# A change to a kernel

A Trainium2 kernel in raw Bass. Each change is traced through the code before it is run; then its result is given, and at the end why.

## The inputs

From the reference program:

~~~python
kernel_name = 'mk_lm_tower_d4_tok_ids512_r4_46eee4'
~~~

The reference program's inputs, by name, type and shape:

~~~text
x: int32 [2, 1024]
L0_tok_feature_table: float32 [121, 37]
L0_tok_special_embed: float32 [4, 128]
L0_tok_W1: float32 [37, 64]
L0_tok_b1: float32 [64]
L0_tok_W2: float32 [64, 128]
L0_tok_b2: float32 [128]
L0_attn_Wq: float32 [128, 128]
L0_attn_bq: float32 [128]
L0_attn_Wk: float32 [128, 128]
L0_attn_bk: float32 [128]
L0_attn_Wv: float32 [128, 128]
L0_attn_bv: float32 [128]
L0_ffn_fc1_w: float32 [512, 128]
L0_ffn_fc1_b: float32 [512]
L0_ffn_fc2_w: float32 [64, 512]
L0_ffn_fc2_b: float32 [64]
L1_attn_w_attn: float32 [128, 1544]
L1_attn_w_proj: float32 [512, 128]
L1_ffn_ln_g: float32 [128]
L1_ffn_ln_b: float32 [128]
L1_ffn_w_r: float32 [8, 128]
L1_ffn_b_r: float32 [8]
L1_ffn_W1: float32 [8, 128, 512]
L1_ffn_b1: float32 [8, 512]
L1_ffn_W2: float32 [8, 512, 128]
L1_ffn_b2: float32 [8, 128]
L2_attn_w_qkv: float32 [384, 128]
L2_attn_w_proj: float32 [128, 128]
L2_attn_b_proj: float32 [128]
L2_ffn_pos_w: float32 [128, 1, 3]
L2_ffn_pos_b: float32 [128]
L2_ffn_qkv_w: float32 [384, 128]
L2_ffn_qkv_b: float32 [384]
L2_ffn_wo_w: float32 [128, 128]
L2_ffn_wo_b: float32 [128]
L3_attn_Lambda_re: float32 [64]
L3_attn_Lambda_im: float32 [64]
L3_attn_B: float32 [64, 128, 2]
L3_attn_C: float32 [128, 64, 2]
L3_attn_D: float32 [128]
L3_attn_log_step: float32 [64]
L3_ffn_gate_w: float32 [128, 16]
L3_ffn_gate_b: float32 [16]
L3_ffn_shared_w1: float32 [128, 192]
L3_ffn_shared_b1: float32 [192]
L3_ffn_shared_w2: float32 [96, 128]
L3_ffn_shared_b2: float32 [128]
L3_ffn_shared_act: float32 [5]
L3_ffn_expert_w1: float32 [16, 128, 192]
L3_ffn_expert_b1: float32 [16, 192]
L3_ffn_expert_w2: float32 [16, 96, 128]
L3_ffn_expert_b2: float32 [16, 128]
L3_ffn_expert_act: float32 [16, 5]
~~~

## The kernel

This version passes the check below. Parts that the changes do not touch are left out, as marked.

~~~python
from contextlib import ExitStack
import numpy as np
import concourse.bass as bass
from concourse import mybir
F32 = mybir.dt.float32
I32 = mybir.dt.int32
ACT = mybir.ActivationFunctionType
ALU = mybir.AluOpType
AX = mybir.AxisListType
P = 128
D = 128
B = 2
# ... lines 13 to 15 left out
CH = S // P
VOC = 121
# ... lines 18 to 21 left out
    def sem(name):
        m.signals.append(nc.alloc_semaphore(prefix + name))
        return m.signals[-1]
# ... lines 25 to 35 left out
RET_H, RET_D = 8, 64
CONST_COLS = {"ident": 128, "interp": 128, "pairmean": 128, "one": 128, "sel8": 8 * 128, "ropecos": S, "ropesin": S,
              "expand": 256, "pid": 1, "lower8": 64, "lower16": 256}
def constants():
    out = {}
    out["ident"] = np.eye(P, dtype=np.float32)
# ... lines 42 to 67 left out
def layernorm(nc, m, name, src, dst, dstT, gain=None, shift=None):
    with ExitStack() as ctx:
# ... lines 70 to 72 left out
        sem = signals(nc, m, f"{name}_")
# ... lines 74 to 104 left out
        def _(pe):
            for t in range(TILES):
                pe.wait_ge(normed, t + 1)
                ins = pe.transpose(ps[:, t // 4, (t % 4) * P:(t % 4 + 1) * P], dst[:, t, :], m.ident)
# ... lines 109 to 111 left out
        def _(act):
            for g in range(TILES // 4):
                act.wait_ge(turned, g + 1)
                out = dstT[:, g * BANK:(g + 1) * BANK]
                if gain is None:
                    act.activation(out, ps[:, g, :], ACT.Copy)
                else:
                    act.activation(out, ps[:, g, :], ACT.Identity, bias=shift, scale=gain)
def load_stage(nc, m, w):
    with ExitStack() as ctx:
        def raw(name, shape, dt=F32):
            return ctx.enter_context(nc.sbuf_tensor(f"raw_{name}", shape, dt))
        sem = signals(nc, m, "")
# ... lines 125 to 172 left out
        def _(act):
            for dst, src in act_loads:
                act.dma_start(dst, src, allow_slow_non_contiguous=True).then_inc(w_turn, 16)
            for i, (_, dst) in enumerate(jobs):
                act.wait_ge(turned, i + 1)
                r, c = dst.shape
                act.activation(dst, ps[0:r, i % 8, 0:c], ACT.Copy).then_inc(copied, 1)
        @block.tensor
        def _(pe):
            pe.wait_ge(w_first, 16 * len(sp_loads))
            for i, (src, dst) in enumerate(jobs):
# ... lines 184 to 188 left out
                pe.transpose(ps[0:r, i % 8, 0:c], src, m.ident[0:c, 0:c]).then_inc(turned, 1)
def stage_l0_tables(nc, m, w):
    with ExitStack() as ctx:
        def sb(name, shape, dt=F32):
            return ctx.enter_context(nc.sbuf_tensor(f"l0_{name}", shape, dt))
        sem = signals(nc, m, "l0_")
# ... lines 195 to 202 left out
        rden = sb("rden", [VOC, B])
# ... lines 204 to 217 left out
        def _(pe):
            pe.transpose(ps_a[0:37, 0:VOC], m.feat[:, :], m.ident[0:VOC, 0:VOC]).then_inc(pe_step, 1)
# ... lines 220 to 226 left out
            pe.transpose(ps_e[:, 0:VOC], emb_n[:, :], m.ident[0:VOC, 0:VOC]).then_inc(pe_step, 1)
# ... lines 228 to 238 left out
            for b in range(B):
                pe.wait_ge(act_step, 8 + b)
                pe.transpose(ps_f[0:VOC, b * VOC:(b + 1) * VOC], prob[:, b, :], m.ident[0:VOC, 0:VOC]).then_inc(pe_step, 1)
# ... lines 242 to 246 left out
        def _(act):
            act.wait_ge(pe_step, 1)
            act.activation(featT[:, :], ps_a[0:37, 0:VOC], ACT.Copy).then_inc(act_step, 1)
            act.wait_ge(pe_step, 2)
            act.activation(m.w1f[:, :], ps_f[:, :], ACT.Copy).then_inc(act_step, 1)
# ... lines 252 to 256 left out
            act.activation(emb_nT[:, :], ps_e[:, 0:VOC], ACT.Copy).then_inc(act_step, 1)
# ... lines 258 to 266 left out
            act.activation(probT[:, :, :].rearrange("p b v -> p (b v)"), ps_f[0:VOC, 0:B * VOC], ACT.Copy).then_inc(act_step, 1)
# ... lines 268 to 288 left out
        def _(dve):
# ... lines 290 to 312 left out
            for b in range(B):
                ins = dve.tensor_scalar(diag[:, b, :], m.ident[0:VOC, 0:VOC], absent[:, b:b + 1], None, ALU.mult)
# ... lines 315 to 324 left out
            for b in range(B):
                att = ps_a[0:VOC, b * 256:b * 256 + D + 1]
                dve.wait_ge(pe_step, 14)
                link(dve.reciprocal(rden[:, b:b + 1], att[:, D:D + 1]))
                link(dve.scalar_tensor_tensor(h1[:, b, :], att[:, 0:D], rden[:, b:b + 1], emb[:, :], ALU.mult, ALU.add))
# ... lines 330 to 334 left out
def stage_l0_ffn(nc, m, w):
    NP = N // 2
    with ExitStack() as ctx:
        def sb(name, shape, dt=F32):
            return ctx.enter_context(nc.sbuf_tensor(f"l0f_{name}", shape, dt))
        sem = signals(nc, m, "l0f_")
# ... lines 341 to 347 left out
        ps_o = ctx.enter_context(nc.psum_tensor("l0f_ps_o", [P, 2, BANK], F32))
# ... lines 349 to 353 left out
        def _(pe):
# ... lines 355 to 375 left out
            for t in range(TILES):
# ... lines 377 to 380 left out
                out = ps_o[:, g % 2, (t % 4) * P:(t % 4 + 1) * P]
# ... lines 382 to 386 left out
        def _(act):
            for b in range(B):
                act.wait_ge(pairs_summed, b + 1)
                act.activation(sT[:, b * BANK:(b + 1) * BANK], ps_s[:, b, :], ACT.Copy).then_inc(pairs_copied, 1)
# ... lines 391 to 396 left out
        def _(dve):
# ... lines 398 to 405 left out
            for g in range(TILES // 4):
                dve.wait_ge(out_ready, g + 1)
                dve.tensor_copy(m.h[:, 4 * g:4 * g + 4, :], ps_o[:, g % 2, :].rearrange("p (t d) -> p t d", t=4)).then_inc(out_done, 1)
# ... lines 409 to 414 left out
        def sb(name, shape, dt=F32):
            return ctx.enter_context(nc.sbuf_tensor(f"l1_{name}", shape, dt))
# ... lines 417 to 426 left out
def l1_gates(nc, m, r):
    with ExitStack() as ctx:
        def sb(name, shape, dt=F32):
            return ctx.enter_context(nc.sbuf_tensor(f"l1g_{name}", shape, dt))
        sem = signals(nc, m, "l1g_")
# ... lines 432 to 441 left out
        def _(pe):
# ... lines 443 to 453 left out
            for t in range(TILES):
                ins = pe.transpose(ps_l[:, 0, t * RET_H:(t + 1) * RET_H], r.LT[:, t * P:(t + 1) * P], m.ident[0:RET_H, 0:RET_H])
# ... lines 456 to 468 left out
        def _(act):
# ... lines 470 to 473 left out
            for t in range(TILES):
                act.wait_ge(v_ready, t + 1)
                act.activation(r.v[:, t, :, 0:RET_D], ps_v[:, t % 2, :].rearrange("p (h d) -> p h d", h=RET_H), ACT.Copy)\
# ... lines 477 to 483 left out
        def _(dve):
# ... lines 485 to 496 left out
            link(dve.reciprocal(w1[:, :], w1[:, :]))
# ... lines 498 to 519 left out
def l1_heads(nc, m, r):
# ... lines 521 to 524 left out
    with ExitStack() as ctx:
        def sb(name, shape, dt=F32):
            return ctx.enter_context(nc.sbuf_tensor(f"l1h_{name}", shape, dt))
        sem = signals(nc, m, "l1h_")
# ... lines 529 to 535 left out
        rden = sb("rden", [P, CH, RET_H])
# ... lines 537 to 558 left out
        def _(pe):
            pe.wait_ge(m.s_wproj1, 16)
            with pe.Fori(0, B) as b:
                def rope(hp):
                    for n in range(4):
                        job, kind, half = 4 * hp + n, n // 2, n % 2
                        cols = slice(kind * HD + hp * P, kind * HD + (hp + 1) * P)
                        x = m.xnT[:, bass.ds(b * S + half * BANK, BANK)]
# ... lines 567 to 570 left out
                def scores(h):
# ... lines 572 to 574 left out
                    pe.nop(nofuse=True)
                    for half in range(2):
                        ins = pe.matmul(wide[:, slot, half * BANK:(half + 1) * BANK], m.sel8[0:8, h * P:(h + 1) * P],
                                        r.LT[:, bass.ds(b * S + half * BANK, BANK)], start=True, stop=True)
# ... lines 579 to 599 left out
                def values(h):
                    pe.wait_ge(diag_ready, b * RET_H + h + 1)
                    pe.wait_ge(off_squared, b * 7 * RET_H + 7 * (h + 1))
                    for g in range(4):
                        y = yps[:, (4 * h + g) % 2, :]
                        pe.wait_ge(y_used, b * YJOBS + max(4 * h + g - 1, 0))
                        for e in range(2):
                            i = 2 * g + e
                            for j in range(i):
                                block_at = OFF[j] + (i - j - 1) * P
                                pe.matmul(y[:, e * 130:e * 130 + 65], sq[:, h % 2, block_at:block_at + P],
                                          r.v[:, bass.ds(b * CH + j, 1), h, :].rearrange("p a d -> p (a d)"), start=(j == 0), stop=(j == i - 1))
                            ins = pe.matmul(y[:, e * 130 + 65:e * 130 + 130], sqd[:, h % 2, i * P:(i + 1) * P],
                                            r.v[:, bass.ds(b * CH + i, 1), h, :].rearrange("p a d -> p (a d)"), start=True, stop=True)
# ... lines 614 to 616 left out
                for g in range(CH // 2):
# ... lines 618 to 621 left out
                    for e in range(2):
                        for c in range(4):
                            ins = pe.transpose(wide[:, slot, e * BANK + c * P:e * BANK + (c + 1) * P],
                                               yn[:, 2 * g + e, c * P:(c + 1) * P], m.ident)
# ... lines 626 to 635 left out
        def _(dve):
            with dve.Fori(0, B) as b:
# ... lines 638 to 646 left out
                def scores(h):
# ... lines 648 to 650 left out
                    dve.tensor_tensor(decay[:, h % 2, :].rearrange("p (i t) -> p i t", i=CH),
                                      wide[:, job % 2, :].rearrange("p (i t) -> p i t", i=CH),
                                      r.Lcol[:, bass.ds(b * CH, CH), h].unsqueeze(2).broadcast_to([P, CH, P]),
                                      ALU.subtract).then_inc(gap_ready, 1)
                    dve.wait_ge(gap_ready, b * RET_H + h + 1)
                    dve.sem_inc(wide_free[job % 2], 1)
                    dve.wait_ge(y_filled, b * YJOBS + 4 * max(h - 1, 0))
                    for j in range(CH - 1):
# ... lines 659 to 661 left out
                        dve.tensor_tensor(sq[:, h % 2, OFF[j]:OFF[j] + width].rearrange("p (i t) -> p i t", t=P),
                                          wide[:, job % 2, 0:width].rearrange("p (i t) -> p i t", t=P),
                                          r.keyfade[:, bass.ds(b, 1), j, j + 1:CH, h].rearrange("p a i -> p (a i)").unsqueeze(2)
                                          .broadcast_to([P, CH - 1 - j, P]), ALU.mult).then_inc(scaled, 1)
                        dve.wait_ge(scaled, b * 7 * RET_H + 7 * h + j + 1)
                        dve.sem_inc(wide_free[job % 2], 1)
# ... lines 668 to 670 left out
                def values(h):
                    for g in range(4):
                        y = yps[:, (4 * h + g) % 2, 0:260].rearrange("p (e k d) -> p e k d", e=2, k=2)
                        dve.wait_ge(y_filled, b * YJOBS + 4 * h + g + 1)
                        fade = r.fade[:, bass.ds(b * CH + 2 * g, 2), h]
# ... lines 676 to 690 left out
                dve.tensor_scalar(rden[:, :, :], yraw[:, :, :, RET_D], 1e-6, None, ALU.max).then_inc(norm_step, 1)
                dve.wait_ge(norm_step, b * 3 + 1)
                dve.reciprocal(rden[:, :, :], rden[:, :, :]).then_inc(norm_step, 1)
                dve.wait_ge(norm_step, b * 3 + 2)
                for i in range(CH):
                    ins = dve.tensor_tensor(yn[:, i, :].rearrange("p (h d) -> p h d", h=RET_H), yraw[:, i, :, 0:RET_D],
                                            rden[:, i, :].unsqueeze(2).broadcast_to([P, RET_H, RET_D]), ALU.mult)
                ins.then_inc(norm_step, 1)
                for g in range(CH // 2):
                    yjob = 4 * RET_H + g
                    dve.wait_ge(y_filled, b * YJOBS + yjob + 1)
                    hh = m.h[:, bass.ds(b * CH + 2 * g, 2), :]
                    dve.tensor_tensor(hh, hh, yps[:, yjob % 2, 0:2 * P].rearrange("p (e d) -> p e d", e=2), ALU.add).then_inc(y_used, 1)
        @block.scalar
        def _(act):
            with act.Fori(0, B) as b:
                def scores(h):
# ... lines 708 to 714 left out
                    act.sem_inc(wide_free[job % 2], 1)
# ... lines 716 to 722 left out
                for g in range(CH // 2):
# ... lines 724 to 726 left out
                    act.activation(yT[:, g % 2, :, :].rearrange("p e n -> p (e n)"), wide[:, job % 2, :], ACT.Copy).then_inc(yT_ready, 1)
                    act.wait_ge(yT_ready, b * 4 + g + 1)
                    act.sem_inc(wide_free[job % 2], 1)
        @block.gpsimd
        def _(pool):
            with pool.Fori(0, B) as b:
# ... lines 733 to 740 left out
                def scores(h):
                    pool.wait_ge(exp_ready, b * RET_H + h + 1)
                    pool.nop(nofuse=True)
# ... lines 744 to 749 left out
def router(nc, m, r, name, E, wrT, lower, extra):
    G = E + extra
    with ExitStack() as ctx:
        def sb(x, shape, dt=F32):
            return ctx.enter_context(nc.sbuf_tensor(f"{name}_{x}", shape, dt))
        sem = signals(nc, m, f"{name}_")
# ... lines 756 to 770 left out
        def _(pe):
# ... lines 772 to 778 left out
            for t in range(TILES):
                ins = pe.transpose(ps_g[0:G, t // 4, (t % 4) * P:(t % 4 + 1) * P], r.gates[:, t, :], m.ident)
# ... lines 781 to 792 left out
        def _(act):
            act.wait_ge(dve_step, 4)
            act.activation(r.gates[:, :, 0:E], lg[:, :, :], ACT.Exp).then_inc(exps, 1)
            for g in range(4):
                act.wait_ge(turned, g + 1)
                act.activation(gT[:, g * BANK:(g + 1) * BANK], ps_g[0:G, g, :], ACT.Copy).then_inc(copied, 1)
        @block.vector
        def _(dve):
# ... lines 801 to 823 left out
            link(dve.reciprocal(mx[:, :], mx[:, :]))
# ... lines 825 to 833 left out
def l1_experts(nc, m, r):
    E, UNITS = 8, 8
    with ExitStack() as ctx:
        def sb(name, shape, dt=F32):
            return ctx.enter_context(nc.sbuf_tensor(f"l1e_{name}", shape, dt))
        sem = signals(nc, m, "l1e_")
# ... lines 840 to 848 left out
        def _(sp):
            with sp.Fori(0, E // 2) as it:
                for k in range(2):
                    e = it * 2 + k
                    sp.wait_ge(down_ready, it * UNITS)
                    sp.dma_start(w1[:, k, :], r.W1_dram[bass.ds(e, 1), :, :].rearrange("e p f -> p (e f)")).then_inc(slot_in[k], 16)
                    sp.dma_start(w2[:, k, :, :], r.W2_dram[bass.ds(e, 1), :, :].rearrange("e (c p) d -> p (e c) d", p=P)).then_inc(slot_in[k], 16)
                    sp.dma_start(b1[:, k, :], r.b1_dram[bass.ds(e, 1), :].rearrange("e (c p) -> p (e c)", p=P),
# ... lines 857 to 892 left out
        def _(dve):
            with dve.Fori(0, E // 2) as it:
                for u in range(UNITS):
                    k, g = u // 4, u % 4
                    dve.wait_ge(down_ready, it * UNITS + u + 1)
                    for t in range(4):
                        hh = m.h[:, 4 * g + t, :]
                        ins = dve.scalar_tensor_tensor(hh, ps_d[:, u % 2, t * P:(t + 1) * P],
                                                       r.gates[:, 4 * g + t, bass.ds(it * 2 + k, 1)], hh, ALU.mult, ALU.add)
# ... lines 902 to 905 left out
        def sb(name, shape, dt=F32):
            return ctx.enter_context(nc.sbuf_tensor(f"l1f_{name}", shape, dt))
# ... lines 908 to 931 left out
def stage_l2_attn(nc, m, w):
    H, HW, ROLL, WIN = 8, 16, 32, 64
    with ExitStack() as ctx:
        def sb(name, shape, dt=F32):
            return ctx.enter_context(nc.sbuf_tensor(f"l2_{name}", shape, dt))
        sem = signals(nc, m, "l2_")
# ... lines 938 to 958 left out
        ps_o = ctx.enter_context(nc.psum_tensor("l2_ps_o", [P, BANK], F32))
        qkv_ready, qkv_in, qk_ready = (sem(x) for x in ("qkv_ready", "qkv_in", "qk_ready"))
        dve_step, exps, o_ready, o_turned, oT_in, moved, yT_in, out_ready, out_used = (
            sem(x) for x in ("dve_step", "exps", "o_ready", "o_turned", "oT_in", "moved", "yT_in", "out_ready", "out_used"))
# ... lines 963 to 965 left out
        def _(pe):
            pe.wait_ge(const_in, 32)
            for b in range(B):
                for g in range(2 * b, 2 * b + 2):
# ... lines 970 to 977 left out
                    pe.wait_ge(o_ready, g + 1)
                    if g >= 1:
                        pe.wait_ge(oT_in, g)
                    for t in range(4):
                        ins = pe.transpose(ps_t[:, t * P:(t + 1) * P], o[:, t, :], m.ident)
# ... lines 983 to 991 left out
                for g in range(2 * b, 2 * b + 2):
                    if g >= 1:
                        pe.wait_ge(out_used, g)
                    for t in range(4):
                        n = (4 * g + t) % CH
                        pe.matmul(ps_o[:, t * P:(t + 1) * P], yT[:, n * P:(n + 1) * P], m.wproj2[:, :], start=True, stop=False)
                        ins = pe.matmul(ps_o[:, t * P:(t + 1) * P], m.one[0:1, :], b_proj[:, :], start=False, stop=True)
                    ins.then_inc(out_ready, 1)
        @block.scalar
        def _(act):
            act.activation(prime[:, :], m.pid, ACT.Exp, scale=-1.0)
            with act.Fori(0, B) as b:
                for half in range(2):
                    g = b * 2 + half
                    act.wait_ge(qkv_ready, g + 1)
                    act.wait_ge(o_ready, g)
                    act.activation(qkv[:, :, :], ps_q[:, :, 0:3 * D], ACT.Copy).then_inc(qkv_in, 1)
# ... lines 1009 to 1012 left out
                    if half == 0:
                        act.activation(oT[:, S - ROLL:S], ps_t[:, 0:ROLL], ACT.Copy)
                        act.activation(oT[:, 0:BANK - ROLL], ps_t[:, ROLL:BANK], ACT.Copy).then_inc(oT_in, 1)
                    else:
                        act.activation(oT[:, BANK - ROLL:S - ROLL], ps_t[:, :], ACT.Copy).then_inc(oT_in, 1)
# ... lines 1018 to 1021 left out
                for h in range(H):
                    act.activation(to[:, 0:15, h, :], of[:, h // 2, h % 2, 0:15, :], ACT.Copy)
                for half in range(2):
                    place = (to[:, 15, 0:4, :] if half == 0 else yT[:, 0:ROLL].rearrange("p (h r) -> p h r", r=8))
                    ins = act.activation(place.rearrange("p (q a) r -> p q a r", a=2), of[:, 2 * half:2 * half + 2, :, 15, :], ACT.Copy)
# ... lines 1027 to 1037 left out
        def _(dve):
            with dve.Fori(0, B) as b:
                for half in range(2):
# ... lines 1041 to 1056 left out
                    link(dve.reciprocal(mx1, mx1))
# ... lines 1058 to 1064 left out
                    dve.sem_inc(o_ready, 1)
                for half in range(2):
                    g = b * 2 + half
                    dve.wait_ge(out_ready, g + 1)
                    hh = m.h[:, bass.ds(g * 4, 4), :]
                    dve.tensor_tensor(hh, hh, ps_o[:, :].rearrange("p (t d) -> p t d", t=4), ALU.add).then_inc(out_used, 1)
TOPK = 16
TH, TW = 8, 16
def stage_l2_ffn(nc, m, w):
    layernorm(nc, m, "ln_l2f", m.h, m.xn, m.xnT)
    with ExitStack() as ctx:
        def sb(name, shape, dt=F32):
            return ctx.enter_context(nc.sbuf_tensor(f"t_{name}", shape, dt))
        r = Core()
        r.xc = sb("xc", [P, N])
        r.v = sb("v", [P, TILES, TH, TW + 1])
        r.wpad = sb("wpad", [P, 2, 2, P])
        r.bpad = sb("bpad", [P, 2, 2])
        r.wo_b = sb("wo_b", [1, D])
        topk_prepare(nc, m, r, w)
        topk_attend(nc, m, r)
def topk_prepare(nc, m, r, w):
    with ExitStack() as ctx:
        def sb(name, shape, dt=F32):
            return ctx.enter_context(nc.sbuf_tensor(f"tp_{name}", shape, dt))
        sem = signals(nc, m, "tp_")
        posw, posb, qkvb = sb("posw", [P, 3]), sb("posb", [P, 1]), sb("qkvb", [1, 3 * D])
        brow = sb("brow", [1, 2, 2, P])
        ps_v = ctx.enter_context(nc.psum_tensor("tp_ps_v", [P, 2, BANK], F32))
        ps_b = ctx.enter_context(nc.psum_tensor("tp_ps_b", [P, BANK], F32))
        loaded, dve_step, pool_step, v_ready, v_done, b_ready = (
            sem(x) for x in ("loaded", "dve_step", "pool_step", "v_ready", "v_done", "b_ready"))
        block = ctx.enter_context(nc.Block())
        @block.sync
        def _(sp):
            sp.dma_start(posw[:, :], w["L2_ffn_pos_w"].rearrange("d a k -> d (a k)")).then_inc(loaded, 16)
            sp.dma_start(posb[:, :], col(w["L2_ffn_pos_b"]), allow_slow_non_contiguous=True).then_inc(loaded, 16)
            sp.dma_start(qkvb[:, :], row(w["L2_ffn_qkv_b"])).then_inc(loaded, 16)
            sp.dma_start(r.wo_b[:, :], row(w["L2_ffn_wo_b"])).then_inc(loaded, 16)
            sp.wait_ge(loaded, 64)
        @block.gpsimd
        def _(pool):
            pool.memset(r.v[:, :, :, TW:TW + 1], 1.0)
            pool.memset(r.wpad[:, :, :, :], 0.0).then_inc(pool_step, 1)
            pool.memset(brow[:, :, :, :], 0.0).then_inc(pool_step, 1)
            pool.wait_ge(loaded, 64)
            pool.wait_ge(pool_step, 2)
            for kind in range(2):
                pool.tensor_copy(r.wpad[:, kind, :, :].rearrange("p g (h x) -> p (g h) x", x=32)[:, :, 0:TW],
                                 m.wqkv3[:, kind, :].rearrange("p (gh d) -> p gh d", d=TW)).then_inc(pool_step, 1)
                pool.tensor_copy(brow[:, kind, :, :].rearrange("p g (h x) -> p (g h) x", x=32)[:, :, 0:TW],
                                 qkvb[:, kind * D:(kind + 1) * D].rearrange("p (gh d) -> p gh d", d=TW)).then_inc(pool_step, 1)
        @block.tensor
        def _(pe):
            pe.wait_ge(pool_step, 6)
            for n in range(4):
                ins = pe.matmul(ps_b[:, n:n + 1], brow[0:1, n // 2, n % 2, :], m.one[0:1, 0:1], start=True, stop=True)
            ins.then_inc(b_ready, 1)
            pe.wait_ge(dve_step, 6)
            for t in range(TILES):
                if t >= 2:
                    pe.wait_ge(v_done, t - 1)
                pe.matmul(ps_v[:, t % 2, 0:D], r.xc[:, t * P:(t + 1) * P], m.wqkv3[:, 2, :], start=True, stop=False)
                pe.matmul(ps_v[:, t % 2, 0:D], m.one[0:1, :], qkvb[:, 2 * D:3 * D], start=False, stop=True).then_inc(v_ready, 1)
        @block.scalar
        def _(act):
            for t in range(TILES):
                act.wait_ge(v_ready, t + 1)
                act.activation(r.v[:, t, :, 0:TW], ps_v[:, t % 2, 0:D].rearrange("p (h d) -> p h d", h=TH), ACT.Copy).then_inc(v_done, 1)
        @block.vector
        def _(dve):
            steps = [0]
            def link(ins):
                steps[0] += 1
                ins.then_inc(dve_step, 1)
                dve.wait_ge(dve_step, steps[0])
            dve.wait_ge(loaded, 64)
            mid = posw[:, 1:2]
            link(dve.tensor_scalar(mid, mid, 1.0, None, ALU.add))
            link(dve.tensor_scalar(r.xc[:, :], m.xnT[:, :], mid, posb[:, 0:1], ALU.mult, ALU.add))
            for b in range(B):
                a, z = b * S, (b + 1) * S
                link(dve.scalar_tensor_tensor(r.xc[:, a + 1:z], m.xnT[:, a:z - 1], posw[:, 0:1], r.xc[:, a + 1:z], ALU.mult, ALU.add))
                link(dve.scalar_tensor_tensor(r.xc[:, a:z - 1], m.xnT[:, a + 1:z], posw[:, 2:3], r.xc[:, a:z - 1], ALU.mult, ALU.add))
            dve.wait_ge(b_ready, 1)
            dve.tensor_copy(r.bpad[:, :, :].rearrange("p a b -> p (a b)"), ps_b[:, 0:4])
def topk_attend(nc, m, r):
    SC = float(D) ** -0.5
    PAIR, FIRST, AHEAD = 2 * TH, 5, 3
    KEPT = 4
    nc.disable_value_cache = True
    with ExitStack() as ctx:
        def sb(name, shape, dt=F32):
# ... lines 1158 to 1177 stand in the diff
        PAIRS = CH // 2
        def sequence(eng, b, step):
            def place(tp):
                return eng.snap(b * (PAIRS * PAIR) + tp * PAIR), eng.snap(b * CH + tp * 2), tp * (2 * P)
            item0, tile0, query0 = place(0)
            for i in range(FIRST):
                step(item0, tile0, query0, i, False)
            with eng.Fori(0, PAIRS - 1) as tp:
                item0, tile0, query0 = place(tp)
                for i in range(FIRST, PAIR + FIRST):
                    step(item0, tile0, query0, i, False)
            item0, tile0, query0 = place(PAIRS - 1)
            for i in range(FIRST, PAIR + FIRST):
                step(item0, tile0, query0, i, True)
        @block.tensor
        def _(pe):
            with pe.Fori(0, B) as b:
                def logits(item0, tile0, i):
                    h, odd, n = i % TH, (i // TH) % 2, item0 + i
                    grp, a = h // 4, 32 * (h % 4)
                    if h == 0:
                        pe.wait_ge(q_in, tile0 + (i // TH + 1))
                    pe.wait_ge(s_free, n + 1)
                    for half in range(2):
                        ins = pe.matmul(ps_s[:, i % 2, half * BANK:(half + 1) * BANK], qs[a:a + TW, odd, grp, :],
                                        kT[a:a + TW, grp, half * BANK:(half + 1) * BANK], start=True, stop=True)
                    ins.then_inc(s_ready, 1)
                def step(item0, tile0, query0, i, last):
                    h, n = i % TH, item0 + i
                    if i < PAIR or not last:
                        pe.wait_ge(kept, n + (KEPT + 1))
                        for j in range(CH):
                            ins = pe.transpose(ps_t[:, j * P:(j + 1) * P], ex[:, i % 4, j * P:(j + 1) * P], m.ident)
# ... lines 1211 to 1220 stand in the diff
                        pe.wait_ge(oT_in, tile + 1)
                        pe.matmul(ps_p[:, 0:P], oT[:, :], m.wo[:, :], start=True, stop=False)
                        pe.matmul(ps_p[:, 0:P], m.one[0:1, :], r.wo_b[:, :], start=False, stop=True).then_inc(out_ready, 1)
# ... lines 1224 to 1233 stand in the diff
                for n in range(8):
                    kind, grp, half = n // 4, (n // 2) % 2, n % 2
                    pe.wait_ge(proj_done, b * 8 + (n + 1))
# ... lines 1237 to 1242 stand in the diff
        @block.scalar
        def _(act):
            def query(tile_rel, query0):
                k = tile_rel % 2
                act.activation(qs[:, k, :, :], qT[:, :, bass.ds(query0 + tile_rel * P, P)], ACT.Copy).then_inc(q_in, 1)
            def all_exp(item0, i):
                act.wait_ge(first_out, item0 + (i + 1))
                act.nop(nofuse=True)
                act.activation(ex[:, i % 4, :], ps_s[:, i % 2, :], ACT.Exp, bias=ntop[:, i % 4:i % 4 + 1], scale=SC).then_inc(s_free, 1)
            def turn(item0, i):
                act.wait_ge(turned, item0 + (i + 1))
                act.activation(exT[:, i % 2, :, :].rearrange("p j q -> p (j q)"), ps_t[:, :], ACT.Copy).then_inc(exT_in, 1)
            def step(item0, tile0, query0, i, last):
                h, n = i % TH, item0 + i
                if i < PAIR or not last:
                    act.wait_ge(left_ready, n + 1)
                    act.activation(left[:, i % 4, :], left[:, i % 4, :], ACT.Exp, bias=ntop[:, i % 4:i % 4 + 1], scale=SC).then_inc(left_exp, 1)
                if 1 <= i <= PAIR or (i > PAIR and not last):
                    turn(item0, i - 1)
                if i + 1 < PAIR or not last:
# ... lines 1263 to 1274 stand in the diff
                    act.wait_ge(proj_ready, b * 8 + n + 1)
                    act.nop(nofuse=True)
# ... lines 1277 to 1282 stand in the diff
                sequence(act, b, step)
        @block.gpsimd
        def _(pool):
            def step(item0, tile0, query0, i, last):
                if i < PAIR or not last:
                    pool.wait_ge(left_exp, item0 + (i + 1))
                    pool.tensor_tensor(ex[:, i % 4, :], ex[:, i % 4, :], left[:, i % 4, :], ALU.subtract).then_inc(kept, 1)
            pool.sem_inc(kept, KEPT)
            with pool.Fori(0, B) as b:
                sequence(pool, b, step)
        @block.vector
        def _(dve):
            def step(item0, tile0, query0, i, last):
                h, n, k = i % TH, item0 + i, i % 2
                logits, rest = ps_s[:, k, :], left[:, i % 4, :]
                if i < PAIR or not last:
                    dve.wait_ge(s_ready, n + 1)
                    dve.nop(nofuse=True)
                    dve.max(top[:, k, 0, :], logits).then_inc(dve_step, 1)
                    dve.wait_ge(dve_step, n * 3 + 1)
                    dve.tensor_scalar(ntop[:, i % 4:i % 4 + 1], top[:, k, 0, 0:1], -SC, None, ALU.mult)
                    dve.wait_ge(kept, n + 1)
                    dve.nop(nofuse=True)
                    dve.match_replace(rest, top[:, k, 0, :], logits, -BIG).then_inc(first_out, 1)
                    dve.wait_ge(first_out, n + 1)
                    dve.nop(nofuse=True)
                    dve.max(top[:, k, 1, :], rest).then_inc(dve_step, 1)
                    dve.wait_ge(dve_step, n * 3 + 2)
# ... lines 1311 to 1330 stand in the diff
def stage_l3_attn(nc, m, w):
    ST = 64
    with ExitStack() as ctx:
        def sb(name, shape, dt=F32):
            return ctx.enter_context(nc.sbuf_tensor(f"l3_{name}", shape, dt))
        r = Core()
        r.B, r.C, r.D = sb("B", [ST, D, 2]), sb("C", [P, ST, 2]), sb("D", [P, 1])
        r.par = sb("par", [P, 3])
        r.w1, r.w2, r.v1, r.v2, r.dd = (sb(x, [P, P]) for x in ("w1", "w2", "v1", "v2", "dd"))
        r.cos, r.sin, r.fade = sb("cos", [P, S]), sb("sin", [P, S]), sb("fade", [P, 1])
        r.par_in = signals(nc, m, "l3_")("par_in")
        with nc.Block() as block:
            @block.sync
            def _(sp):
                for half in range(2):
                    for i, name in enumerate(("Lambda_re", "Lambda_im", "log_step")):
                        sp.dma_start(r.par[half * ST:(half + 1) * ST, i:i + 1], col(w["L3_attn_" + name]),
                                     allow_slow_non_contiguous=True).then_inc(r.par_in, 16)
                sp.dma_start(r.B[:, :, :], w["L3_attn_B"]).then_inc(r.par_in, 16)
                sp.dma_start(r.C[:, :, :], w["L3_attn_C"]).then_inc(r.par_in, 16)
                sp.dma_start(r.D[:, :], col(w["L3_attn_D"]), allow_slow_non_contiguous=True).then_inc(r.par_in, 16)
        r.n_par = 9 * 16
        layernorm(nc, m, "ln_l3a", m.h, m.xn, m.xnT)
        ssm_prepare(nc, m, r, ST)
        ssm_run(nc, m, r)
def ssm_prepare(nc, m, r, ST):
    with ExitStack() as ctx:
        def sb(name, shape, dt=F32):
            return ctx.enter_context(nc.sbuf_tensor(f"l3p_{name}", shape, dt))
        small = sb("small", [P, 32])
        names = ("step angle turns r half sh sr c s a b den t1 t2 gr gi magr pc ps").split()
        v = {name: small[:, i:i + 1] for i, name in enumerate(names)}
        power = sb("power", [P, 2, 12])
        tmp = sb("tmp", [P, 2, S // 2])
        bbar = sb("bbar", [ST, 2, D])
        tb = sb("tb", [ST, 2, D])
        x1, x2 = sb("x1", [P, 2, ST]), sb("x2", [P, 2, ST])
        ps_b = ctx.enter_context(nc.psum_tensor("l3p_ps_b", [P, BANK], F32))
        ps_c = ctx.enter_context(nc.psum_tensor("l3p_ps_c", [P, BANK], F32))
        sem = signals(nc, m, "l3p_")
        dve_step, act_step, outs, turned, x_ready = (sem(k) for k in ("dve_step", "act_step", "outs", "turned", "x_ready"))
        TWO_PI = 2.0 * np.pi
        TWO_PI_HI = 6.28125
        ROUND = 12582912.0
        PI_BELOW = 3.1415925
        block = ctx.enter_context(nc.Block())
        @block.scalar
        def _(act):
            act.wait_ge(r.par_in, r.n_par)
            act.activation(v["step"], r.par[:, 2:3], ACT.Exp).then_inc(act_step, 1)
            act.wait_ge(act_step, 1)
            act.activation(r.fade[:, :], r.par[:, 0:1], ACT.Exp, scale=v["step"]).then_inc(act_step, 1)
            act.wait_ge(dve_step, 7)
            act.activation(v["sr"], v["r"], ACT.Sin).then_inc(act_step, 1)
            act.activation(v["sh"], v["half"], ACT.Sin).then_inc(act_step, 1)
            act.wait_ge(turned, 1)
            act.activation(r.w1[:, :], ps_b[:, 0:P], ACT.Copy)
            act.activation(r.w2[:, 0:ST], ps_b[:, ST:2 * ST], ACT.Copy)
            act.activation(r.w2[:, ST:P], ps_b[:, 0:ST], ACT.Copy, scale=-1.0)
            act.activation(r.v1[:, :], ps_c[:, 0:P], ACT.Copy)
            act.activation(r.v2[:, :], ps_c[:, P:2 * P], ACT.Copy)
        @block.gpsimd
        def _(pool):
            pool.wait_ge(r.par_in, r.n_par)
            pool.tensor_scalar(x1[:, 0, :], r.C[:, :, 0], 2.0, None, ALU.mult)
            pool.tensor_scalar(x1[:, 1, :], r.C[:, :, 1], -2.0, None, ALU.mult)
            pool.tensor_scalar(x2[:, 0, :], r.C[:, :, 1], -2.0, None, ALU.mult)
            pool.tensor_scalar(x2[:, 1, :], r.C[:, :, 0], -2.0, None, ALU.mult)
            pool.tensor_scalar(r.dd[:, :], m.ident, r.D[:, 0:1], None, ALU.mult).then_inc(x_ready, 1)
        @block.tensor
        def _(pe):
            pe.wait_ge(x_ready, 1)
            pe.transpose(ps_c[:, 0:P], x1[:, :, :].rearrange("p a s -> p (a s)"), m.ident)
            pe.transpose(ps_c[:, P:2 * P], x2[:, :, :].rearrange("p a s -> p (a s)"), m.ident)
            pe.wait_ge(outs, 1)
            pe.transpose(ps_b[:, 0:ST], bbar[:, 0, :], m.ident[0:ST, 0:ST])
            pe.transpose(ps_b[:, ST:P], bbar[:, 1, :], m.ident[0:ST, 0:ST]).then_inc(turned, 1)
        @block.vector
        def _(dve):
            steps = [0]
# ... lines 1411 to 1425 left out
            link(dve.reciprocal(v["den"], v["den"]))
# ... lines 1427 to 1456 left out
def ssm_run(nc, m, r):
    JOBS = N // BANK
    with ExitStack() as ctx:
        def sb(name, shape, dt=F32):
            return ctx.enter_context(nc.sbuf_tensor(f"l3r_{name}", shape, dt))
        sem = signals(nc, m, "l3r_")
# ... lines 1463 to 1466 left out
        ps_o = ctx.enter_context(nc.psum_tensor("l3r_ps_o", [P, 2, BANK], F32))
        bu_ready, bu_used, z_ready, y_ready, u_ready, v_ready, out_ready, out_used = (
            sem(k) for k in ("bu_ready", "bu_used", "z_ready", "y_ready", "u_ready", "v_ready", "out_ready", "out_used"))
        block = ctx.enter_context(nc.Block())
        @block.tensor
        def _(pe):
# ... lines 1473 to 1478 left out
            for j in range(JOBS):
# ... lines 1480 to 1483 left out
                if j >= 2:
                    pe.wait_ge(out_used, j - 1)
                for t in range(4):
                    c = slice(t * P, (t + 1) * P)
                    pe.matmul(ps_o[:, j % 2, c], u[:, j % 2, c], r.v1[:, :], start=True, stop=False)
                    pe.matmul(ps_o[:, j % 2, c], v[:, j % 2, c], r.v2[:, :], start=False, stop=False)
                    ins = pe.matmul(ps_o[:, j % 2, c], m.xnT[:, j * BANK + t * P:j * BANK + (t + 1) * P], r.dd[:, :], start=False, stop=True)
                ins.then_inc(out_ready, 1)
        @block.vector
        def _(dve):
            def add(j):
                dve.wait_ge(out_ready, j + 1)
                hh = m.h[:, 4 * j:4 * j + 4, :]
                dve.tensor_tensor(hh, hh, ps_o[:, j % 2, :].rearrange("p (t d) -> p t d", t=4), ALU.add).then_inc(out_used, 1)
# ... lines 1498 to 1527 left out
        def sb(name, shape, dt=F32):
            return ctx.enter_context(nc.sbuf_tensor(f"l3f_{name}", shape, dt))
# ... lines 1530 to 1536 left out
        sem = signals(nc, m, "l3f_")
# ... lines 1538 to 1553 left out
def l3_expert_scalars(nc, m, r):
    G = L3_E + 1
    with ExitStack() as ctx:
        size, ex = (ctx.enter_context(nc.sbuf_tensor(f"l3s_{x}", [P, G, 2], F32)) for x in ("size", "ex"))
        ps = ctx.enter_context(nc.psum_tensor("l3s_ps", [P, BANK], F32))
        sem = signals(nc, m, "l3s_")
# ... lines 1560 to 1562 left out
        def _(pe):
            pe.wait_ge(r.s_par, r.n_par)
            pairs = r.raw_b1[:, :].rearrange("e (i two) -> e i two", two=2)
            for k in range(2):
                ins = pe.transpose(ps[0:L3_I, k * G:(k + 1) * G], pairs[:, :, k], m.ident[0:G, 0:G])
# ... lines 1568 to 1597 left out
def l3_experts(nc, m, r, w):
# ... lines 1599 to 1601 left out
    with ExitStack() as ctx:
        def sb(name, shape, dt=F32):
            return ctx.enter_context(nc.sbuf_tensor(f"l3e_{name}", shape, dt))
        sem = signals(nc, m, "l3e_")
# ... lines 1606 to 1619 left out
        def _(sp):
# ... lines 1621 to 1625 left out
            def expert(e):
                return (w["L3_ffn_expert_w1"][bass.ds(e, 1), :, :].rearrange("e p f -> p (e f)"),
                        w["L3_ffn_expert_w2"][bass.ds(e, 1), :, :].rearrange("e p f -> p (e f)"))
# ... lines 1629 to 1665 left out
        def _(act):
            def unit(it, u):
                g, n, e = u % GROUPS, it * UNITS + u, it * 2 + u // GROUPS
                act.wait_ge(u_ready, n + 1)
                act.nop(nofuse=True)
                if g == 0:
                    act.activation(limit[:, (u // GROUPS) % 2, :], r.u_limit[:, bass.ds(e, 1), :].rearrange("p a k -> p (a k)"),
                                   ACT.Copy).then_inc(limit_in, 1)
                act.activation(up_[:, g, :], ps_u[0:L3_I, u % 2, :], ACT.Identity, bias=r.u_bias[:, bass.ds(e, 1)]).then_inc(u_out, 1)
                act.wait_ge(g_clipped, n + 1)
                act.nop(nofuse=True)
                act.activation(sig[:, g, :], gate[:, g, :], ACT.Sigmoid, bias=r.ag_bias[:, bass.ds(e, 1)],
                               scale=r.raw_act[0:L3_I, bass.ds(e, 1), 0]).then_inc(sig_ready, 1)
# ... lines 1679 to 1685 left out
        def _(pool):
            def unit(it, u):
# ... lines 1688 to 1691 left out
                pool.nop(nofuse=True)
# ... lines 1693 to 1700 left out
        def _(dve):
            def clip(it, u):
                g, n, e = u % GROUPS, it * UNITS + u, it * 2 + u // GROUPS
                dve.wait_ge(g_ready, n + 1)
                dve.tensor_scalar(gate[:, g, :], ps_g[0:L3_I, u % 2, :], r.g_high[:, bass.ds(e, 1)], r.g_low[:, bass.ds(e, 1)],
                                  ALU.min, ALU.max).then_inc(g_clipped, 1)
            def hidden(it, u):
                g, n, e = u % GROUPS, it * UNITS + u, it * 2 + u // GROUPS
                dve.wait_ge(sig_ready, n + 1)
                dve.scalar_tensor_tensor(sig[:, g, :], gate[:, g, :], r.g_bias[:, bass.ds(e, 1)], sig[:, g, :], ALU.add, ALU.mult)\
# ... lines 1711 to 1713 left out
                dve.scalar_tensor_tensor(te[:, g, :], up_[:, g, :], r.raw_act[0:L3_I, bass.ds(e, 1), 2], sig[:, g, :],
                                         ALU.add, ALU.mult).then_inc(te_ready, 1)
            def add(it, u):
# ... lines 1717 to 1719 left out
                for t in range(4):
                    hh = m.h[:, 4 * g + t, :]
                    ins = dve.scalar_tensor_tensor(hh, ps_d[:, u % 2, t * P:(t + 1) * P], r.gates[:, 4 * g + t, bass.ds(e, 1)], hh,
                                                   ALU.mult, ALU.add)
                ins.then_inc(down_free, 1)
            dve.sem_inc(down_free, 2)
# ... lines 1726 to 1744 left out
        def sb(name, shape, dt=F32):
            m.__dict__[name] = ctx.enter_context(nc.sbuf_tensor(name, shape, dt))
# ... lines 1747 to 1810 left out
~~~

## The check

Each version is built for the chip and then run in the instruction-level simulator with its race detector on. The run must end, and the outputs must be finite and agree with the reference within bounds. A version can fail by a data race, a semaphore race, a deadlock, NaN or inf, wrong values, a read of memory that it has not written, or a refusal by the build. The simulator fills memory that was never written with NaN and refuses most reads of bytes that still belong to an earlier tile.

## Change 1, to the kernel above

~~~diff
--- before.py
+++ after.py
@@ -1158,20 +1158,23 @@
             return ctx.enter_context(nc.sbuf_tensor(f"ta_{name}", shape, dt))
         sem = signals(nc, m, "ta_")
         qT, kT = sb("qT", [P, 2, S]), sb("kT", [P, 2, S])
+        vseq = sb("vseq", [P, CH, TH, TW + 1])
         qs = sb("qs", [P, 2, 2, P])
         top, ntop = sb("top", [P, 2, 2, 8]), sb("ntop", [P, 4])
         left = sb("left", [P, 4, S])
         ex = sb("ex", [P, 4, S])
         exT = sb("exT", [P, 2, CH, P])
+        acc = sb("acc", [P, 2, P])
         rden, o, oT = sb("rden", [P, TH]), sb("o", [P, D]), sb("oT", [P, D])
         prime = sb("prime", [P, 1])
         ps_s = ctx.enter_context(nc.psum_tensor("ta_ps_s", [P, 2, S], F32))
         ps_t = ctx.enter_context(nc.psum_tensor("ta_ps_t", [P, S], F32))
         ps_o = ctx.enter_context(nc.psum_tensor("ta_ps_o", [P, BANK], F32))
         ps_p = ctx.enter_context(nc.psum_tensor("ta_ps_p", [P, BANK], F32))
-        proj_ready, proj_done, q_in = sem("proj_ready"), sem("proj_done"), sem("q_in")
+        proj_ready, proj_done, q_in, v_in = sem("proj_ready"), sem("proj_done"), sem("q_in"), sem("v_in")
         s_ready, s_free, first_out, dve_step, left_ready, left_exp, kept, turned, exT_in = (
             sem(x) for x in ("s_ready", "s_free", "first_out", "dve_step", "left_ready", "left_exp", "kept", "turned", "exT_in"))
+        acc_out, acc_turned = sem("acc_out"), sem("acc_turned")
         values_done, rden_ready, o_ready, o_turned, oT_in, out_ready, out_used = (
             sem(x) for x in ("values_done", "rden_ready", "o_ready", "o_turned", "oT_in", "out_ready", "out_used"))
         block = ctx.enter_context(nc.Block())
@@ -1211,10 +1214,16 @@
                         ins.then_inc(turned, 1)
                     if i + AHEAD < PAIR or not last:
                         logits(item0, tile0, i + AHEAD)
+                    if i >= TH and h == 1:
+                        tile = tile0 + (i // TH - 1)
+                        pe.wait_ge(acc_out, tile + 2)
+                        pe.wait_ge(out_used, tile + 1)
+                        for grp in range(2):
+                            ins = pe.transpose(ps_p[:, grp * P:(grp + 1) * P], acc[:, grp, :], m.ident)
+                        ins.then_inc(acc_turned, 1)
                     if i >= TH and h == 2:
                         tile = tile0 + (i // TH - 1)
-                        pe.wait_ge(o_ready, tile + 2)
-                        pe.wait_ge(out_used, tile + 1)
+                        pe.wait_ge(o_ready, tile + 1)
                         pe.transpose(ps_p[:, 0:P], o[:, :], m.ident).then_inc(o_turned, 1)
                     if i >= TH and h == 3:
                         tile = tile0 + (i // TH - 1)
@@ -1224,10 +1233,11 @@
                     if i < PAIR or not last:
                         pe.wait_ge(exT_in, n + 1)
                         if h == 0:
-                            pe.wait_ge(o_ready, tile0 + (i // TH + 1))
+                            pe.wait_ge(acc_out, tile0 + (i // TH + 1))
+                        a, grp = 32 * (h % 4), h // 4
                         for j in range(CH):
-                            ins = pe.matmul(ps_o[:, h * (TW + 1):(h + 1) * (TW + 1)], exT[:, i % 2, j, :],
-                                            r.v[:, bass.ds(b * CH + j, 1), h, :].rearrange("p a d -> p (a d)"), start=(j == 0), stop=(j == CH - 1))
+                            ins = pe.matmul(ps_o[a:a + TW + 1, grp * P:(grp + 1) * P], vseq[:, j, h, :], exT[:, i % 2, j, :],
+                                            start=(j == 0), stop=(j == CH - 1))
                         if h == TH - 1:
                             ins.then_inc(values_done, 1)
                 pe.wait_ge(out_used, b * CH + 1)
@@ -1237,6 +1247,7 @@
                     pe.matmul(ps_p[:, :], r.wpad[:, kind, grp, :], r.xc[:, bass.ds(b * S + half * BANK, BANK)],
                               start=True, stop=True).then_inc(proj_ready, 1)
                 pe.wait_ge(proj_done, b * 8 + 9)
+                pe.wait_ge(v_in, b + 1)
                 for i in range(AHEAD):
                     logits(pe.snap(b * (PAIRS * PAIR)), pe.snap(b * CH), i)
                 sequence(pe, b, step)
@@ -1263,12 +1274,16 @@
                     all_exp(item0, i + 1)
                 if h == 3 and (i < TH or not last):
                     query(i // TH + 1, query0)
+                if i >= TH and h == 0:
+                    act.wait_ge(values_done, tile0 + i // TH)
+                    act.activation(acc[:, :, :].rearrange("p g q -> p (g q)"), ps_o[:, 0:2 * P], ACT.Copy).then_inc(acc_out, 1)
                 if i >= TH and h == 2:
                     act.wait_ge(o_turned, tile0 + i // TH)
                     act.activation(oT[:, :], ps_p[:, 0:P], ACT.Copy).then_inc(oT_in, 1)
             act.activation(prime[:, :], m.pid, ACT.Exp, scale=-1.0)
             act.sem_inc(proj_done, 1)
             act.sem_inc(s_free, 2)
+            act.sem_inc(acc_out, 1)
             with act.Fori(0, B) as b:
                 for n in range(8):
                     kind, grp, half = n // 4, (n // 2) % 2, n % 2
@@ -1277,6 +1292,8 @@
                     to = (qT, kT)[kind]
                     act.activation(to[:, grp, half * BANK:(half + 1) * BANK], ps_p[:, :], ACT.Identity,
                                    bias=r.bpad[:, kind, grp:grp + 1]).then_inc(proj_done, 1)
+                act.activation(vseq[:, :, :, :].rearrange("p j h d -> p j (h d)"), r.v[:, bass.ds(b * CH, CH), :, :].rearrange("p j h d -> p j (h d)"),
+                               ACT.Copy).then_inc(v_in, 1)
                 act.wait_ge(proj_done, b * 8 + 9)
                 query(0, 0)
                 all_exp(act.snap(b * (PAIRS * PAIR)), 0)
@@ -1311,20 +1328,19 @@
                     dve.nop(nofuse=True)
                     dve.match_replace(rest, top[:, k, 1, :], rest, -BIG).then_inc(left_ready, 1)
                     dve.sem_inc(dve_step, 1)
-                if i >= TH and h == 1:
+                if i >= TH and h == 2:
                     tile = tile0 + (i // TH - 1)
-                    acc = ps_o[:, 0:TH * (TW + 1)].rearrange("p (h d) -> p h d", h=TH)
-                    dve.wait_ge(values_done, tile + 1)
-                    dve.reciprocal(rden[:, :], acc[:, :, TW]).then_inc(rden_ready, 1)
+                    out = ps_p[:, 0:2 * P].rearrange("p (h d) -> p h d", h=TH)
+                    dve.wait_ge(acc_turned, tile + 1)
+                    dve.reciprocal(rden[:, :], out[:, :, TW]).then_inc(rden_ready, 1)
                     dve.wait_ge(rden_ready, tile + 1)
-                    dve.tensor_tensor(o[:, :].rearrange("p (h d) -> p h d", h=TH), acc[:, :, 0:TW],
+                    dve.tensor_tensor(o[:, :].rearrange("p (h d) -> p h d", h=TH), out[:, :, 0:TW],
                                       rden[:, :].unsqueeze(2).broadcast_to([P, TH, TW]), ALU.mult).then_inc(o_ready, 1)
                 if i >= TH and h == 4:
                     tile = tile0 + (i // TH - 1)
                     dve.wait_ge(out_ready, tile + 1)
                     hh = m.h[:, bass.ds(tile, 1), :]
                     dve.tensor_tensor(hh, hh, ps_p[:, 0:P].unsqueeze(1), ALU.add).then_inc(out_used, 1)
-            dve.sem_inc(o_ready, 1)
             dve.sem_inc(out_used, 1)
             with dve.Fori(0, B) as b:
                 sequence(dve, b, step)
~~~

### Trace

1. Hunks in order.
   - Declarations: new SBUF `vseq` [128, 8, 8, 17] and `acc` [128, 2, 128]; new semaphores `v_in`, `acc_out`, `acc_turned`.
   - PE step: at `h == 1`, two transposes of `acc` into `ps_p[:, 0:256]`. At `h == 2`, the wait becomes `o_ready >= tile + 1`.
   - PE values: the output moves from `ps_o` columns of 17 on all partitions to `ps_o[a:a + TW + 1, grp * P:(grp + 1) * P]`, with `vseq` stationary and `exT` moving. The guard becomes `acc_out`.
   - PE prologue: `v_in >= b + 1`.
   - ACT: copies `ps_o[:, 0:2 * P]` to `acc` at `h == 0`; primes `acc_out` by 1; copies `r.v` to `vseq` per b.
   - DVE: normalisation moves to `h == 2` and reads `ps_p`; the prime of `o_ready` goes.

2. Space and banks. `vseq` is 8*8*17*4 = 4352 B and `acc` is 1024 B per partition. The whole SBUF total cannot be formed from the printed lines. PSUM: `ps_s` 8 KiB, `ps_t` 4 KiB, `ps_o` 2 KiB and `ps_p` 2 KiB make 16 KiB, all eight banks, as before.

3. Is the new matmul legal? Stationary `vseq[:, j, h, :]` is [128, 17] and moving `exT[:, i % 2, j, :]` is [128, 128], so the output is 17 partitions by 128 columns, starting at 0, 32, 64 or 96. The Trainium skill's TensorE page takes the column tile from the output's start partition at those four values. The shape and the start close.

4. Do accumulation groups disturb each other? Heads 0 and 4 share quadrant 0 of the bank, in columns 0:128 and 128:256. Head 0's eight matmuls end at j = 7 before head 4's first one issues. A later `start=True` clears bits but keeps data, so head 0's finished sums survive.

5. Who writes `vseq` before PE reads it? ACT copies eight tiles of `r.v`, all 17 columns including the ones column that `topk_prepare` memset, then raises `v_in`. PE waits `v_in >= 1` for b = 0 and 2 for b = 1. For b = 1 the overwrite follows ACT's wait on `values_done` at the last `h == 0` step (i = 32), which PE reaches only after its last values item 31. Closed on both sides.

6. Can the `ps_o` handshake hang? First tile, i = 0: PE needs `acc_out >= 1`, met by the prime. At i = 7 the last value matmul raises `values_done` to 1; it needs `exT_in` 8, from ACT step 8's `turn(7)`, which precedes ACT's own `values_done` wait in that step. ACT then copies and sets `acc_out` to 2. PE step 8 needs `acc_out >= tile0 + 2` = 2 before head 0 of the next tile. At step 9 PE needs `tile + 2` = 2, already met.
   Middle trip: with `tile0` = 2, ACT at i = 8 waits for `values_done >= 3` and PE for `acc_out >= 4`, the prime plus three copies. Last: i = 32 with `tile0` = 6 gives `values_done` 8 and `acc_out` 9; PE at i = 33 waits `tile + 2` = 7 + 2 = 9. The first values wait for b = 1 asks 8 + 1 = 9. No cycle here.

7. Is `ps_p` safe among its users? At `h == 1` PE waits `out_used >= tile + 1`: 1 from DVE's prime, then one per finished tile. The two transposes raise `acc_turned`. DVE at `h == 2` waits it, takes the reciprocal, waits `rden_ready`, multiplies, and raises `o_ready`. PE then waits `o_ready >= tile + 1`, 1 for tile 0, which agrees with the removed prime. Only then does it overwrite `ps_p[:, 0:P]`. DVE's h = 2 work ahead of that wait depends on earlier logits and on `kept` with its lead of 4, so the wait does not hold DVE behind PE. The columns 128:256 stay until the next tile, after `out_used`. Closed.

8. Is `acc` overwritten too early? ACT writes it for the next tile after `values_done`, raised by a later PE instruction than the transposes; the skill has matmuls start and complete in program order. Closed.

9. Do the index meanings survive the transpose? `acc` partition 32*(h%4)+d in group h//4 becomes column (h//4)*128 + 32*(h%4) + d = 32h + d. `out` views 256 columns as 8 by 32, so `out[:, h, 0:16]` and `out[:, h, 16]` are the right sums and denominator.

10. Which bytes does `ps_o[:, 0:2 * P]` read, and who wrote them? The matmuls write partitions 0:17, 32:49, 64:81 and 96:113 only, 68 partitions. Partitions 17:32, 49:64, 81:96 and 113:128 are also in the ACT read. All of `topk_attend` that touches `ps_o` is printed: the value matmuls are its only writers, and no memset or wider matmul precedes the first copy at i = 8. The PSUM page says inactive partitions of a written quadrant get the bit set but keep their data untouched. So those 60 partitions hold nothing this tensor wrote, either never written or left from an earlier tensor in that bank.

11. Could the unused rows be harmless? `out` never reads columns 17:32 of a head, so pure movement of the rows would not alter a used number. The check, however, refuses the read itself, at ACT's first copy. If the read were let through with NaN fill, the skill describes a PE transpose as a matmul against identity; whether NaN spreads to the other columns is not settled by the page. The earlier padding `pool.memset(r.wpad[:, :, :, :], 0.0)` covers gaps in q and k only; `vseq` has 17 columns and no gap columns, so it writes nothing there.

12. Weighing. Semaphore counts, slot reuse, bank use and index layout all close. The one open item occurs on every schedule at the first `acc` copy: a 128-partition read of a bank where only 68 partitions were written. The forecast is a refused read of unwritten or stale PSUM, with NaN the next possibility if that read is permitted. Some chance of passing remains if leftover finite data in that bank is accepted.

Verdict before the run: it reads memory that it has not written, or goes out of bounds (chance of passing: 14 in 100).

### Result

The version read memory that it had not written, or went out of bounds.

~~~text
RuntimeError: Attempt to read data for psum tensor ta_ps_o (id: 36) accessed memory that's potentially conflicting with
  - l1r_ps_b (line 761, 
~~~

## Trying a fix

Steps 10 and 11 found this. The message's tensor `ta_ps_o`, id 36, is read over 128 partitions although its matmuls write 68. The conflicting name `l1r_ps_b`, to which the cut "line 761" belongs, is the earlier tensor whose bytes remain in the gap partitions.

~~~diff
--- before.py
+++ after.py
@@ -1277,5 +1277,8 @@
                 if i >= TH and h == 0:
                     act.wait_ge(values_done, tile0 + i // TH)
-                    act.activation(acc[:, :, :].rearrange("p g q -> p (g q)"), ps_o[:, 0:2 * P], ACT.Copy).then_inc(acc_out, 1)
+                    for q in range(4):
+                        a = 32 * q
+                        ins = act.activation(acc[a:a + TW + 1, :, :].rearrange("p g q -> p (g q)"), ps_o[a:a + TW + 1, 0:2 * P], ACT.Copy)
+                    ins.then_inc(acc_out, 1)
                 if i >= TH and h == 2:
                     act.wait_ge(o_turned, tile0 + i // TH)
@@ -1284,5 +1287,4 @@
             act.sem_inc(proj_done, 1)
             act.sem_inc(s_free, 2)
-            act.sem_inc(acc_out, 1)
             with act.Fori(0, B) as b:
                 for n in range(8):
@@ -1305,4 +1307,5 @@
                     pool.wait_ge(left_exp, item0 + (i + 1))
                     pool.tensor_tensor(ex[:, i % 4, :], ex[:, i % 4, :], left[:, i % 4, :], ALU.subtract).then_inc(kept, 1)
+            pool.memset(acc[:, :, :], 0.0).then_inc(acc_out, 1)
             pool.sem_inc(kept, KEPT)
             with pool.Fori(0, B) as b:
~~~

Each copy now reads only the 17 partitions that the matmuls wrote, at starts 0, 32, 64 and 96. Pool zeroes the gap rows of `acc` once, so the full transposes stay finite. The memset supplies the prime of `acc_out`; PE waits for it before `values_done` can release ACT, so the counts are unchanged. No SBUF or PSUM is added. What remains is the detector's view of this ordering through PE, and a later fault the first one hid. Chance of passing: 84 in 100.

The patched version passed the check.

The run confirms that reading only the four written bands of `ps_o`, with the gap rows of `acc` zeroed in SBUF, passes the check; the patched version was not run on a chip. The patch cures the fault and keeps the transposed layout. It gives up the single copy for four, while the memset replaces ACT's prime of `acc_out`. Zeroing `ps_o[:, 0:2 * P]` once before the first value matmul would be another place; it was not tried.

## Why change 1 failed

The rule is the check's: most reads of bytes that still belong to an earlier tile are refused, and ACT's copy of `ps_o` was one of them. Before the change the value matmuls wrote columns 0:136 on all 128 partitions, and DVE's view `ps_o[:, 0:TH * (TW + 1)]` read exactly those.

On a chip the rows would hold leftover data. Finite leftovers would contribute zero to the columns that `out` uses; what a leftover NaN or inf would do is left open here.

The trace in hindsight. Step 10 decided it. Steps 5 and 6 give false step numbers: `PAIR` is `2 * TH` = 16 and the steps of a pair end at i = `PAIR + FIRST - 1` = 20, so `i` never reaches 31, 32 or 33. The last `h == 0` step is i = 16, PE's last values item in a pair is at i = 15, and the last transposes of `acc` come at i = 17. The counts themselves hold: with `tile0` = 6, ACT at i = 16 waits for `values_done` 8 and brings `acc_out` to 9, and at i = 17 `tile` is 6 + 17 // 8 - 1 = 7, so PE waits for 7 + 2 = 9. The ordering argued in step 5 holds too. Step 7's clause that the wait does not hold DVE behind PE is too strong: at `h == 2` DVE does wait for `acc_turned`, which PE raises at its `h == 1` step. There is no cycle, because everything that PE needs from DVE up to that point comes from DVE's work ahead of that wait. The failing run confirms step 11's statement that the check refuses the read and settles the doubt left in step 12. The NaN question stays open: in the patched version the gap rows of `acc` are zeros.

To carry over. When a matmul's output is narrowed to fewer partitions than its reader copies, count the written partitions against those read, and find a writer of the remaining rows under that tensor's name.
